# A change to a kernel

A Trainium2 kernel in Tile for eight cores. Each change is traced through the code before it is run; then its result is given, and at the end why.

## The inputs

From the reference program:

~~~python
kernel_name = 'mk_seq_postln_d1_jaxref_r4_bf6818'
~~~

The reference program's inputs, by name, type and shape, before any split over the cores:

~~~text
L0_attn_x: bfloat16 [4, 2048, 256]
L0_attn_Wqkv: bfloat16 [768, 256]
L0_attn_bqkv: bfloat16 [768]
L0_attn_Wpre: bfloat16 [16, 16]
L0_attn_Wpost: bfloat16 [16, 16]
L0_attn_Wout: bfloat16 [256, 256]
L0_attn_bout: bfloat16 [256]
L0_ffn_ln_gamma: bfloat16 [256]
L0_ffn_ln_beta: bfloat16 [256]
L0_ffn_mu: bfloat16 [256, 16, 16]
L0_ffn_scale: bfloat16 [1]
L0_ffn_w1: bfloat16 [16, 256, 64]
L0_ffn_b1: bfloat16 [16, 64]
L0_ffn_w2: bfloat16 [16, 64, 256]
L0_ffn_b2: bfloat16 [16, 256]
~~~

## The kernel

This version passes the check below.

~~~python
import contextlib
import ml_dtypes
import numpy as np
import concourse.bass as bass
from concourse import mybir
from concourse.kernels.custom_comms.operand import get_peer_info
from concourse.libnrt import ArmIdentity
BF = mybir.dt.bfloat16
F32 = mybir.dt.float32
ACT = mybir.ActivationFunctionType
ALU = mybir.AluOpType
AX = mybir.AxisListType.X
ENG = mybir.EngineType
POOL = mybir.EngineType.Pool
N = 2048
C = 256
OWN = 1024
NBLK = 8
NHB = 16
NSTEP = 128
LAG = 2
Z_LO, Z_HI, S_MAX2 = 1e-25, 1e30, 900.0
QK_SCALE = 0.25
LN_EPS = 1e-5
BATCH = ("core_a", "core_b")
def input_shard_spec():
    return {"L0_attn_x": (BATCH, None, None)}
def _peer(arm, rank):
    me = arm.logical
    to = next(
        k for k in (ArmIdentity(i, n=128) for i in range(128)) if k.logical == me - me % 8 + rank
    )
    return get_peer_info(arm.pa, to.pa)
def kernel(tc, ins, outs):
    nc = tc.nc
    nc_allow = nc.allow_low_precision(reason="bf16 operands")
    with nc_allow, nc.allow_non_contiguous_dma(reason="small weight layouts"):
        _body(tc, ins, outs)
def _body(tc, ins, outs):
    nc = tc.nc
    V, S, G, T = nc.vector, nc.scalar, nc.gpsimd, nc.tensor
    x = ins["L0_attn_x"]
    out = outs[0]
    pid = nc.partition_id()
    half = pid % 2
    bf = ml_dtypes.bfloat16
    inv = 1.0 / 10000.0 ** (np.arange(0, 16, 2, dtype=np.float32) / 16)
    fr = np.arange(N, dtype=np.float32)[None, :] * inv[:, None]
    cos_d = nc.inline_tensor(np.tile(np.cos(fr), (16, 1)).astype(bf), name="cos_t")
    sin_d = nc.inline_tensor(np.tile(np.sin(fr), (16, 1)).astype(bf), name="sin_t")
    p = np.arange(128)
    cst = np.zeros((128, 394), np.float32)
    cst[:, 392] = (p // 16) % 2 == 0
    cst[:, 393] = (p // 16) % 2 == 1
    cst[:, :128] = np.eye(128)
    cst[:, 128:136] = (p[:, None] % 8) == np.arange(8)[None, :]
    cst[:16, 136:264] = (p[None, :] // 8) == np.arange(16)[:, None]
    cst[:8, 264:392] = (p[None, :] // 16) == np.arange(8)[:, None]
    cst_d = nc.inline_tensor(cst.astype(bf), name="cst_t")
    st = contextlib.ExitStack()
    with st:
        cp = st.enter_context(tc.sbuf_pool(name="const", bufs=1))
        keep = st.enter_context(tc.sbuf_pool(name="keep", bufs=1))
        xs = keep.tile([128, 16, C], BF, name="xs")
        xv = x[0, :, :]
        cs = cp.tile([128, 394], BF, name="cs")
        wq = cp.tile([128, 6, C], BF, name="wq")
        brow = cp.tile([1, 512], BF, name="brow")
        bz = cp.tile([128, C], BF, name="bz")
        bv_b = cp.tile([128, C], BF, name="bv_b")
        onesb = cp.tile([128, 128], BF, name="onesb")
        V.memset(bz[:], 0.0)
        V.memset(onesb[:], 1.0)
        wpp = cp.tile([16, 32], BF, name="wpp")
        cos_s = keep.tile([128, N], BF, name="cos_s")
        sin_s = keep.tile([128, N], BF, name="sin_s")
        own, oth = half * OWN, OWN - half * OWN
        nc.sync.dma_start(out=cs[:], in_=cst_d[:, :])
        nc.scalar.dma_start(out=wq[:], in_=ins["L0_attn_Wqkv"][:, :].rearrange("(t p) c -> p t c", p=128))
        for k, (base, o) in enumerate(((own, 0), (own, 512), (oth, 0), (oth, 512))):
            eng = nc.sync if k % 2 == 0 else nc.scalar
            eng.dma_start(
                out=xs[:, k * 4 : (k + 1) * 4, :],
                in_=xv[bass.ds(base + o, 512), :].rearrange("(t p) c -> p t c", p=128),
            )
            if k == 0:
                nc.sync.dma_start(out=cos_s[:, 0:OWN], in_=cos_d[:, bass.ds(own, OWN)])
                nc.scalar.dma_start(out=sin_s[:, 0:OWN], in_=sin_d[:, bass.ds(own, OWN)])
        nc.sync.dma_start(out=cos_s[:, OWN:N], in_=cos_d[:, bass.ds(oth, OWN)])
        nc.scalar.dma_start(out=sin_s[:, OWN:N], in_=sin_d[:, bass.ds(oth, OWN)])
        G.dma_start(out=brow[:], in_=ins["L0_attn_bqkv"][0:512].unsqueeze(0))
        G.dma_start(out=wpp[:, 0:16], in_=ins["L0_attn_Wpre"][:, :].rearrange("g h -> h g"))
        G.dma_start(out=wpp[:, 16:32], in_=ins["L0_attn_Wpost"][:, :].rearrange("g h -> h g"))
        scl = cp.tile([128, 1], BF, name="scl")
        G.dma_start(out=scl[:], in_=ins["L0_ffn_scale"][:].partition_broadcast(128))
        G.dma_start(out=bv_b[:], in_=ins["L0_attn_bqkv"][512:768].partition_broadcast(128))
        G.dma_start(out=bz[0:1, :], in_=ins["L0_attn_bout"][:].unsqueeze(0))
        ident = cs[:, 0:128]
        mask8 = cs[:, 128:136]
        e16 = cs[0:16, 136:264]
        e8 = cs[0:8, 264:392]
        wo = cp.tile([128, 2, C], BF, name="wo")
        nc.sync.dma_start(out=wo[:], in_=ins["L0_attn_Wout"][:, :].rearrange("(t p) c -> p t c", p=128))
        vecs = cp.tile([128, 2, C], BF, name="vecs")
        for i, nm in enumerate(["L0_ffn_ln_gamma", "L0_ffn_ln_beta"]):
            G.dma_start(out=vecs[:, i, :], in_=ins[nm][:].partition_broadcast(128))
        gam_b, bet_b = (vecs[:, i, :] for i in range(2))
        mu = cp.tile([128, 2, C], BF, name="mu")
        G.dma_start(out=mu[:], in_=ins["L0_ffn_mu"][:, :, :].rearrange("(c p) e s -> p c (e s)", p=128))
        w1 = cp.tile([128, 2, 16, 64], BF, name="w1")
        for c in range(2):
            G.dma_start(
                out=w1[:, c], in_=ins["L0_ffn_w1"][:, c * 128 : (c + 1) * 128, :].rearrange("e p h -> p e h")
            )
        w2 = cp.tile([128, 8, C], BF, name="w2")
        G.dma_start(
            out=w2[:], in_=ins["L0_ffn_w2"][:, :, :].rearrange("e h d -> (e h) d").rearrange("(k p) d -> p k d", p=128)
        )
        b1r = cp.tile([8, 128], BF, name="b1r")
        G.dma_start(out=b1r[:], in_=ins["L0_ffn_b1"][:, :].rearrange("(k e) h -> k (e h)", e=2))
        b2r = cp.tile([8, 2, C], BF, name="b2r")
        G.dma_start(out=b2r[:], in_=ins["L0_ffn_b2"][:, :].rearrange("(c e) d -> e c d", c=2))
        kT = keep.tile([128, 2, N], BF, name="kT")
        qT = keep.tile([128, 2, OWN], BF, name="qT")
        vv = keep.tile([128, 16, C], BF, name="vv")
        xT = keep.tile([128, 2, N], BF, name="xT")
        x1a = xT[:].rearrange("p c n -> p (c n)").bitcast(F32).rearrange("p (b c) -> p b c", c=C)
        xn1 = keep.tile([128, NBLK, C + 1], BF, name="xn1")
        dsp = cos_s[:].rearrange("p (b c) -> p b c", c=C)
        cmb = sin_s[:].rearrange("p (b e n) -> p b e n", e=2, n=128)
        zc = keep.tile([128, NBLK], F32, name="zc")
        wT = cp.tile([128, 2, 2, 2, 16, 8], BF, name="wT")
        wvT = cp.tile([128, 2, C], BF, name="wvT")
        wpb = cp.tile([128, 32], BF, name="wpb")
        bqk = cp.tile([128, 4], F32, name="bqk")
        brp = cp.tile([1, 2, 2, 16, 8], BF, name="brp")
        wblk = cp.tile([128, 16, 8], BF, name="wblk")
        muu = cp.tile([128, 2, C], BF, name="muu")
        woT = cp.tile([128, 2, C], BF, name="woT")
        b1T = cp.tile([128, 8], F32, name="b1T")
        gamf = cp.tile([128, C], F32, name="gamf")
        mhalf = cp.tile([128, 2], F32, name="mhalf")
        epsc = cp.tile([128, 1], F32, name="epsc")
        onesf = cp.tile([128, 1], F32, name="onesf")
        part = keep.tile([128, 2, C + 2], F32, name="part")
        hbd = keep.tile([128, 8, 32], BF, name="hbd")
        zall = keep.tile([128, NSTEP], F32, name="zall")
        fl = keep.tile([128, NSTEP + 4], F32, name="fl")
        V.memset(mhalf[:], -0.5)
        V.memset(epsc[:], LN_EPS)
        hmask = cp.tile([128, 2], F32, name="hmask")
        cgam = cp.tile([128, 1], F32, name="cgam")
        V.memset(cgam[:], (1.0 + LN_EPS) ** -0.5)
        V.memset(onesf[:], 1.0)
        G.memset(xn1[:, :, C : C + 1], 1.0)
        G.memset(part[:, :, C + 1 : C + 2], 0.0)
        G.memset(hbd[:], 0.0)
        qp = st.enter_context(tc.sbuf_pool(name="qp", bufs=2))
        pp = st.enter_context(tc.sbuf_pool(name="pp", bufs=4))
        ap_ = st.enter_context(tc.sbuf_pool(name="ap", bufs=2))
        ep = st.enter_context(tc.sbuf_pool(name="ep", bufs=2))
        psL = st.enter_context(tc.psum_pool(name="psL", bufs=2))
        wu0 = ep.tile([128, 2, 512], BF, name="ta", bufs=2)
        V.memset(wu0[:], 0.0)
        psA = st.enter_context(tc.psum_pool(name="psA", bufs=2))
        psO = st.enter_context(tc.psum_pool(name="psO", bufs=1))
        psM = st.enter_context(tc.psum_pool(name="psM", bufs=1))
        def w_tr(t):
            pool, nm = (psM, "pm") if t % 2 else (psO, "oacc")
            ps = pool.tile([128, 2, 128], BF, name=nm)
            for c in range(2):
                T.transpose(ps[:, c, :], wq[:, t, c * 128 : (c + 1) * 128], ident)
            if t < 4:
                s_, hh = t // 2, (t % 2) * 8
                for c in range(2):
                    (V.tensor_copy if c == 0 else S.copy)(
                        wT[:, c, s_, :, hh : hh + 8, :],
                        ps[:, c, :].rearrange("p (h t d) -> p t h d", h=8, t=2),
                    )
            else:
                return lambda: S.copy(wvT[:, :, (t - 4) * 128 : (t - 3) * 128], ps[:])
        def x_tr(tg):
            ps = psL.tile([128, 2, 2, 128], BF, name="lg")
            for c in range(2):
                for t in range(2):
                    T.transpose(ps[:, c, t, :], xs[:, tg * 2 + t, c * 128 : (c + 1) * 128], ident)
            (V.tensor_copy if tg % 2 == 0 else S.copy)(
                xT[:, :, tg * 256 : (tg + 1) * 256], ps[:].rearrange("p c t n -> p c (t n)")
            )
        def proj_mm(s_, ch):
            rk = ep.tile([128, 2, 512], BF, name="rk", bufs=4)
            for t in range(2):
                ps = psA.tile([128, 512], F32, name="pa")
                for c in range(2):
                    T.matmul(
                        ps[:],
                        lhsT=wT[:, c, s_, t].rearrange("p h d -> p (h d)"),
                        rhs=xT[:, c, ch * 512 : (ch + 1) * 512],
                        start=c == 0,
                        stop=c == 1,
                    )
                S.activation(rk[:, t, :], ps[:], ACT.Identity, bias=bqk[:, s_ * 2 + t : s_ * 2 + t + 1])
            return rk
        def rope(rk, ch, dst, E, lo=0, hi=512):
            n = hi - lo
            sl = slice(ch * 512 + lo, ch * 512 + hi)
            ta = ep.tile([128, 2, 512], BF, name="ta", bufs=2)
            tb = ep.tile([128, 2, 512], BF, name="tb", bufs=2)
            V.tensor_tensor(
                out=ta[:, :, 0:n],
                in0=rk[:, :, lo:hi],
                in1=cos_s[:, sl].unsqueeze(1).to_broadcast([128, 2, n]),
                op=ALU.mult,
            )
            for t in range(2):
                E.tensor_tensor(out=tb[:, t, 0:n], in0=rk[:, 1 - t, lo:hi], in1=sin_s[:, sl], op=ALU.mult)
            V.tensor_tensor(out=dst[:, 0, sl], in0=ta[:, 0, 0:n], in1=tb[:, 0, 0:n], op=ALU.subtract)
            V.tensor_tensor(out=dst[:, 1, sl], in0=ta[:, 1, 0:n], in1=tb[:, 1, 0:n], op=ALU.add)
        qm, Pt, Wz, at, oacc, osb = {}, {}, {}, {}, {}, {}
        def qmix(qt, qsl, E, s0=0, s1=16):
            for c in range(2):
                E.tensor_tensor(
                    out=qt[:, c, s0:s1],
                    in0=qsl[:, c, s0 * 8 : s1 * 8]
                    .rearrange("p (s i) -> p s i", i=8)
                    .unsqueeze(2)
                    .to_broadcast([128, s1 - s0, 16, 8]),
                    in1=wpb[:, 0:16].unsqueeze(1).unsqueeze(3).to_broadcast([128, s1 - s0, 16, 8]),
                    op=ALU.mult,
                )
        def make_qmix(blk):
            qm[blk] = qp.tile([128, 2, 16, 16, 8], BF, name="qmix")
            qmix(qm[blk], qT[:, :, blk * 128 : (blk + 1) * 128], G)
        man = tc.manual_schedule(engines={ENG.PE, ENG.Activation, ENG.DVE, POOL})
        man.__enter__()
        wu = psL.tile([128, 512], F32, name="lg")
        for _ in range(9):
            T.matmul(wu[:], lhsT=wu0[:, 0, 0:128], rhs=wu0[:, 1], start=True, stop=True)
        for t in (0, 1):
            w_tr(t)
        x_tr(0)
        x_tr(1)
        for s_ in range(2):
            V.tensor_copy(
                brp[:, s_], brow[:, s_ * 256 : (s_ + 1) * 256].rearrange("o (h t d) -> o t h d", h=16, t=2)
            )
        ps = psM.tile([128, 512], F32, name="pm")
        for s_ in range(2):
            for t in range(2):
                k = 32 + s_ * 2 + t
                T.matmul(
                    ps[:, k : k + 1],
                    lhsT=brp[:, s_, t].rearrange("o h d -> o (h d)"),
                    rhs=onesb[0:1, 0:1],
                    start=True,
                    stop=True,
                )
        T.matmul(ps[:, 0:32], lhsT=e16, rhs=wpp[:], start=True, stop=True)
        V.tensor_copy(bqk[:], ps[:, 32:36])
        V.tensor_copy(hmask[:], cs[:, 392:394])
        V.tensor_copy(wpb[:], ps[:, 0:32])
        rk0 = proj_mm(0, 0)
        for t in (2, 3):
            w_tr(t)
        x_tr(2)
        x_tr(3)
        rk1 = proj_mm(1, 0)
        rope(rk0, 0, qT, V, 0, 128)
        qm[0] = qp.tile([128, 2, 16, 16, 8], BF, name="qmix")
        qmix(qm[0], qT[:, :, 0:128], V, 0, 2)
        x_tr(4)
        x_tr(5)
        rk2 = proj_mm(1, 1)
        rope(rk1, 0, kT, V)
        x_tr(6)
        x_tr(7)
        rk3 = proj_mm(1, 2)
        rope(rk2, 1, kT, G)
        wv_cp = [w_tr(4), w_tr(5)]
        rk4 = proj_mm(1, 3)
        for f in wv_cp:
            f()
        rope(rk3, 2, kT, V)
        rope(rk4, 3, kT, G)
        qmix(qm[0], qT[:, :, 0:128], G, 2, 4)
        for s0 in (4, 8, 12):
            qmix(qm[0], qT[:, :, 0:128], G, s0, s0 + 4)
        V.tensor_tensor(
            out=wblk[:],
            in0=wpb[:, 16:32].unsqueeze(2).to_broadcast([128, 16, 8]),
            in1=mask8.unsqueeze(1).to_broadcast([128, 16, 8]),
            op=ALU.mult,
        )
        def v_proj(j2, pool=psM, nm="pm"):
            ps = pool.tile([128, 2, C], F32, name=nm)
            for j in range(2):
                jc = j2 * 2 + j
                for c in range(2):
                    T.matmul(
                        ps[:, j],
                        lhsT=xT[:, c, jc * 128 : (jc + 1) * 128],
                        rhs=wvT[:, c, :],
                        start=c == 0,
                        stop=c == 1,
                    )
            V.tensor_tensor(
                out=vv[:, j2 * 2 : j2 * 2 + 2, :],
                in0=ps[:],
                in1=bv_b[:].unsqueeze(1).to_broadcast([128, 2, C]),
                op=ALU.add,
            )
        def prep_wout(os_):
            for o in os_:
                ps = psM.tile([128, 2, 128], BF, name="pm")
                for c in range(2):
                    T.transpose(ps[:, c, :], wo[:, o, c * 128 : (c + 1) * 128], ident)
                V.tensor_copy(woT[:, :, o * 128 : (o + 1) * 128], ps[:])
        mun = {}
        def prep_mu():
            ps = psM.tile([128, 2, 2, 128], BF, name="pm")
            for e in range(2):
                for c in range(2):
                    T.transpose(ps[:, e, c, :], mu[:, c, e * 128 : (e + 1) * 128], ident)
            muT = ep.tile([128, 2, C], F32, name="ta", bufs=2)
            V.tensor_copy(muT[:], ps[:].rearrange("p e c d -> p e (c d)"))
            nr = ep.tile([128, 4], F32, name="nr", bufs=1)
            sq = ep.tile([128, C], F32, name="jk", bufs=1)
            for e in range(2):
                S.activation(sq[:], muT[:, e], ACT.Square, accum_out=nr[:, e : e + 1])
            V.tensor_scalar(out=nr[:, 0:2], in0=nr[:, 0:2], scalar1=1e-24, scalar2=None, op0=ALU.max)
            G.tensor_tensor(out=nr[:, 0:2], in0=nr[:, 0:2], in1=mhalf[:], op=ALU.pow)
            G.tensor_tensor(out=nr[:, 2:4], in0=nr[:, 0:2], in1=scl[:].to_broadcast([128, 2]), op=ALU.mult)
            G.tensor_tensor(out=gamf[:], in0=gam_b, in1=cgam[:].to_broadcast([128, C]), op=ALU.mult)
            mun[0] = (muT, nr)
        def prep_mu2():
            muT, nr = mun[0]
            mub = ep.tile([128, 2, C], BF, name="mub", bufs=1)
            for e in range(2):
                V.tensor_scalar(
                    out=mub[:, e], in0=muT[:, e], scalar1=nr[:, 2 + e : 3 + e], scalar2=None, op0=ALU.mult
                )
            mun[1] = mub
        def prep_mu3():
            mub = mun[1]
            ps = psM.tile([128, 2, 2, 128], BF, name="pm")
            for c in range(2):
                for e in range(2):
                    T.transpose(ps[:, c, e, :], mub[:, e, c * 128 : (c + 1) * 128], ident)
            V.tensor_copy(muu[:], ps[:].rearrange("p c e n -> p c (e n)"))
        def prep_ffn2():
            ps = psM.tile([128, 128], BF, name="pm")
            T.transpose(ps[:, 0:8], b1r[:], ident[0:8, 0:8])
            V.tensor_copy(b1T[:], ps[:, 0:8])
        lt = {}
        def z_to_w(z):
            rz = pp.tile([128, 1], F32, name="rz")
            V.reciprocal(rz[:], z)
            wz = pp.tile([128, 128], BF, name="wz")
            V.tensor_scalar(
                out=wz[:], in0=wblk[:].rearrange("p g i -> p (g i)"), scalar1=rz[:], scalar2=None, op0=ALU.mult
            )
            return wz
        def qk_mm(dst, qt, s, q, cs_=(0, 1)):
            for c in cs_:
                T.matmul(
                    dst,
                    lhsT=qt[:, c, s].rearrange("p g i -> p (g i)"),
                    rhs=kT[:, c, q * 512 : (q + 1) * 512],
                    start=c == 0,
                    stop=c == 1,
                )
        def qk(n, q, c):
            blk, s = n // 16, n % 16
            if c == 0:
                if q == 0:
                    Pt[n] = pp.tile([128, N], BF, name="P")
                    Wz[n] = pp.tile([128, 2], F32, name="zz")
                if q % 2 == 0:
                    lt[0] = psL.tile([128, 1024], F32, name="lg")
            o = (q % 2) * 512
            qk_mm(lt[0][:, o : o + 512], qm[blk], s, q, (c,))
            if c == 0:
                return
            if q % 2 == 1:
                h = q // 2
                S.activation(
                    Pt[n][:, h * 1024 : (h + 1) * 1024],
                    lt[0][:],
                    ACT.Exp,
                    scale=QK_SCALE,
                    accum_out=Wz[n][:, h : h + 1],
                )
        def z_step(n):
            zz = Wz[n]
            V.tensor_tensor(out=zall[:, n : n + 1], in0=zz[:, 0:1], in1=zz[:, 1:2], op=ALU.add)
            Wz[n] = z_to_w(zall[:, n : n + 1])
        def post_mm(P, wz, a, s, jq, jls=(0, 1, 2, 3), act=False, pa=None):
            for jl in jls:
                if jl == 0:
                    lt[1] = psA.tile([128, 512], F32, name="pa") if pa is None else pa
                pa = lt[1]
                jc = jq * 4 + jl
                T.matmul(
                    pa[:, jl * 128 : (jl + 1) * 128],
                    lhsT=P[:, jc * 128 : (jc + 1) * 128],
                    rhs=wz[:],
                    start=True,
                    stop=True,
                )
                if jl == 3:
                    (S.copy if act else V.tensor_copy)(
                        a[:, jq * 4 : (jq + 1) * 4, :, s * 8 : (s + 1) * 8],
                        pa[:].rearrange("p (j g i) -> p j g i", j=4, g=16),
                    )
        def post(m, jq, jl):
            hb, s = m // 8, m % 8
            if s == 0 and jq == 0 and jl == 0:
                at[hb] = ap_.tile([128, 16, 16, 64], BF, name="at")
            k = (m - (NSTEP - 4)) * 4 + jq
            act = k in (0, 2, 6, 8) or (jq % 2 == 0 and (10 <= m < 15 or m >= 16 and m % 16 in (5, 6)))
            post_mm(Pt[m], Wz[m], at[hb], s, jq, (jl,), act)
        def av_mm(oa, a, jcs, lo=0, hi=64, off=0):
            for jc in jcs:
                for hp in range(8):
                    t, g = hp % 4, hp // 4
                    T.matmul(
                        oa[t * 32 : (t + 1) * 32, g, :, lo - off : hi - off],
                        lhsT=vv[:, jc, hp * 32 : (hp + 1) * 32],
                        rhs=a[:, jc, 2 * hp : 2 * hp + 2, lo:hi],
                        start=jc == 0 and g == 0,
                        stop=jc == 15 and g == 1,
                        tile_position=(0, t * 32),
                    )
        def av_out(oa, oT, o, n=64):
            tmp = ep.tile([128, 2, 64], F32, name="avt", bufs=1)
            V.tensor_scalar(out=tmp[:, :, 0:n], in0=oa[:, :, 0, :], scalar1=hmask[:, 0:1], scalar2=None, op0=ALU.mult)
            V.scalar_tensor_tensor(
                out=oT[:, :, o : o + n],
                in0=oa[:, :, 1, :],
                scalar=hmask[:, 1:2],
                in1=tmp[:, :, 0:n],
                op0=ALU.mult,
                op1=ALU.add,
            )
        def av_tile(hb):
            oacc[hb] = psO.tile([128, 2, 2, 64], F32, name="oacc")
            return oacc[hb]
        def av_end(hb):
            blk, b2 = hb // 2, hb % 2
            if b2 == 0:
                osb[blk] = ep.tile([128, 2, 128], BF, name="oT")
            av_out(oacc[hb], osb[blk], b2 * 64)
        def av(hb):
            av_mm(av_tile(hb), at[hb], range(0, 16))
            av_end(hb)
        def epilogue(oT, bsl, fb=None, tail=False):
            def at_blk(t):
                return t[:, bsl, :].rearrange("p o c -> p (o c)")
            py = psM.tile([128, C], F32, name="pm")
            T.matmul(py[:], lhsT=onesb[:], rhs=bz[:], start=True, stop=False)
            for c in range(2):
                T.matmul(py[:], lhsT=oT[:, c, :], rhs=woT[:, c, :], start=False, stop=c == 1)
            r = ep.tile([128, C], F32, name="r")
            V.tensor_tensor(out=r[:], in0=py[:], in1=at_blk(xs), op=ALU.add)
            mv = ep.tile([128, 16], F32, name="mv")
            V.bn_stats(mv[:, 0:6], r[:])
            V.bn_aggr(mv[:, 6:8], mv[:, 0:6])
            mean, var = mv[:, 6:7], mv[:, 7:8]
            for k, e in ((10, LN_EPS * LN_EPS / (1.0 + LN_EPS)), (11, LN_EPS)):
                V.tensor_scalar(out=mv[:, k : k + 1], in0=var, scalar1=e, scalar2=None, op0=ALU.add)
                G.tensor_tensor(out=mv[:, k : k + 1], in0=mv[:, k : k + 1], in1=mhalf[:, 0:1], op=ALU.pow)
            def x1_out():
                V.tensor_scalar(
                    out=at_blk(x1a), in0=r[:], scalar1=mean, scalar2=mv[:, 11:12], op0=ALU.subtract, op1=ALU.mult
                )
            t = ep.tile([128, C], F32, name="t")
            V.scalar_tensor_tensor(out=t[:], in0=r[:], scalar=mean, in1=gamf[:], op0=ALU.subtract, op1=ALU.mult)
            xn = xn1[:, bsl, 0:C].rearrange("p o c -> p (o c)")
            V.scalar_tensor_tensor(out=xn, in0=t[:], scalar=mv[:, 10:11], in1=bet_b, op0=ALU.mult, op1=ALU.add)
            yield
            yield
            pu = psM.tile([128, 2, 128], BF, name="pm")
            for c in range(2):
                T.transpose(pu[:, c, :], xn[:, c * 128 : (c + 1) * 128], ident)
            xuT = ep.tile([128, 2, 128], BF, name="xuT")
            V.tensor_copy(xuT[:], pu[:])
            jk = ep.tile([128, C], F32, name="jk", bufs=1)
            S.activation(jk[:], xn, ACT.Square, accum_out=mv[:, 12:13])
            V.tensor_scalar(out=mv[:, 13:14], in0=mv[:, 12:13], scalar1=1e-24, scalar2=None, op0=ALU.max)
            G.tensor_tensor(out=mv[:, 15:16], in0=mv[:, 13:14], in1=mhalf[:, 0:1], op=ALU.pow)
            if tail:
                x1_out()
            yield
            pl = psM.tile([128, C], F32, name="pm")
            for c in range(2):
                T.matmul(pl[:], lhsT=xuT[:, c, :], rhs=muu[:, c, :], start=c == 0, stop=c == 1)
            zcb = zc[:, bsl]
            if fb is None:
                ex = at_blk(dsp)
                S.activation(ex, pl[:], ACT.Exp, scale=mv[:, 15:16], accum_out=zcb)
            else:
                identf, lgT, nsl = fb
                lgn = ep.tile([128, C], F32, name="t")
                V.tensor_scalar(out=lgn[:], in0=pl[:], scalar1=mv[:, 15:16], scalar2=None, op0=ALU.mult)
                mx = ep.tile([128, 2], F32, name="mx")
                V.tensor_reduce(out=mx[:, 0:1], in_=lgn[:], axis=AX, op=ALU.max)
                V.tensor_scalar(out=mx[:, 1:2], in0=mx[:, 0:1], scalar1=-1.0, scalar2=None, op0=ALU.mult)
                exf = ep.tile([128, C], BF, name="exf")
                S.activation(exf[:], lgn[:], ACT.Exp, bias=mx[:, 1:2], accum_out=zcb)
                ex = exf[:]
                pt = psM.tile([128, 2, 128], F32, name="pm")
                for e in range(2):
                    T.transpose(pt[:, e, :], lgn[:, e * 128 : (e + 1) * 128], identf)
                V.tensor_copy(lgT[:, :, nsl], pt[:])
            yield
            pc = psM.tile([128, 2, 128], BF, name="pm")
            for e in range(2):
                T.transpose(pc[:, e, :], ex[:, e * 128 : (e + 1) * 128], ident)
            V.tensor_copy(cmb[:, bsl].rearrange("p o e n -> p (o e) n"), pc[:])
            yield
            if not tail:
                x1_out()
        epi = {}
        POSTS = {
            NSTEP - 2: ((0,), (1,), (2, 3), (4, 5)),
            NSTEP - 1: ((6,), (7,), (8, 9), (10, 11)),
        }
        def posts(n, q):
            if n in POSTS:
                return [(NSTEP - 4 + k // 4, k % 4) for k in POSTS[n][q]]
            return [(n - LAG, q)] if n >= LAG else []
        for n in range(NSTEP):
            if n % 16 == 4 and n // 16 + 1 < NBLK:
                make_qmix(n // 16 + 1)
            m = n - LAG
            for q in range(4):
                for k in range(2):
                    qk(n, q, k)
                for pm_, pq in posts(n, q):
                    for jl in range(4):
                        post(pm_, pq, jl)
                if n == 0 and q == 1:
                    v_proj(0)
                    v_proj(1, psO, "oacc")
                if n == 0 and q == 2:
                    v_proj(2, psA, "pa")
                    v_proj(3, psA, "pa")
                if q == 0 and 0 < n < NSTEP:
                    z_step(n - 1)
            if m >= 8 and m % 8 == 1:
                av(m // 8 - 1)
            if n == 1:
                rope(rk0, 0, qT, V, 128, 512)
                V.tensor_tensor(out=fl[:, NSTEP + 2 : NSTEP + 3], in0=scl[:], in1=scl[:], op=ALU.mult)
                V.tensor_scalar(
                    out=fl[:, NSTEP : NSTEP + 1],
                    in0=fl[:, NSTEP + 2 : NSTEP + 3],
                    scalar1=S_MAX2,
                    scalar2=None,
                    op0=ALU.is_le,
                )
            if 1 <= n < 5:
                v_proj(n + 3)
            if n == 8:
                man.__exit__(None, None, None)
                man = tc.manual_schedule(engines={ENG.PE})
                man.__enter__()
            if n == 10:
                prep_wout((0,))
            if n == 12:
                prep_wout((1,))
            if n == 13:
                prep_mu()
            if n == 15:
                prep_mu2()
            if n == 17:
                prep_mu3()
            if n == 34:
                prep_ffn2()
            if n == 11:
                rope(proj_mm(0, 1), 1, qT, V)
            if m >= 16 and m % 16 == 5:
                epi[0] = epilogue(osb[m // 16 - 1], bass.ds(m // 16 - 1, 1))
            if m >= 16 and 5 <= m % 16 < 11:
                next(epi[0], None)
        man.__exit__(None, None, None)
        man = tc.manual_schedule(engines={ENG.PE, ENG.DVE, ENG.Activation})
        man.__enter__()
        z_step(NSTEP - 1)
        V.tensor_scalar(out=fl[:, 0:NSTEP], in0=zall[:], scalar1=Z_LO, scalar2=None, op0=ALU.is_ge)
        V.scalar_tensor_tensor(
            out=fl[:, 0:NSTEP], in0=zall[:], scalar=Z_HI, in1=fl[:, 0:NSTEP], op0=ALU.is_le, op1=ALU.mult
        )
        V.tensor_reduce(out=fl[:, NSTEP + 1 : NSTEP + 2], in_=fl[:, 0 : NSTEP + 1], axis=AX, op=ALU.add)
        av_mm(av_tile(NHB - 1), at[NHB - 1], range(0, 10), 0, 56)
        lw = [psL.tile([128, 1024], F32, name="lg") for _ in range(2)]
        for jq in range(4):
            post_mm(
                Pt[NSTEP - 1],
                Wz[NSTEP - 1],
                at[NHB - 1],
                7,
                jq,
                act=jq % 2 == 0,
                pa=lw[jq - 2][:, 0:512] if jq >= 2 else None,
            )
        av_mm(oacc[NHB - 1], at[NHB - 1], range(10, 16), 0, 56)
        pf = psM.tile([128, 512], F32, name="pm")
        T.matmul(pf[0:1, 0:1], lhsT=fl[:, NSTEP + 1 : NSTEP + 2], rhs=onesf[:], start=True, stop=True)
        flag = ep.tile([1, 1], mybir.dt.int32, name="flag", bufs=1)
        av_out(oacc[NHB - 1][:, :, :, 0:56], osb[NBLK - 1], 64, 56)
        V.tensor_scalar(
            out=flag[:], in0=pf[0:1, 0:1], scalar1=128.0 * (NSTEP + 1) - 0.5, scalar2=None, op0=ALU.is_lt
        )
        ob8 = psA.tile([128, 512], F32, name="pa")
        ob8 = ob8[:, 0:32].rearrange("p (g a i) -> p g a i", g=2, a=2)
        av_mm(ob8, at[NHB - 1], range(0, 16), 56, 64, 56)
        av_out(ob8, osb[NBLK - 1], 120, 8)
        man.__exit__(None, None, None)
        def slot_mm(ps, e, bs):
            for b in bs:
                T.matmul(
                    ps[:, 0 : C + 1],
                    lhsT=dsp[:, b, e * 128 : (e + 1) * 128],
                    rhs=xn1[:, b, :],
                    start=b == 0,
                    stop=b == NBLK - 1,
                )
        def slot_out(ps, e):
            (V.tensor_copy if e == 0 else S.copy)(part[:, e, 0 : C + 1], ps[:, 0 : C + 1])
        man = tc.manual_schedule(engines={ENG.PE, ENG.DVE, ENG.Activation})
        man.__enter__()
        last = epilogue(osb[NBLK - 1], bass.ds(NBLK - 1, 1), tail=True)
        next(last)
        sl = [psL.tile([128, 1024], F32, name="lg") for _ in range(2)]
        for e in range(2):
            slot_mm(sl[e], e, range(NBLK - 1))
        next(last)
        next(last)
        fv = nc.values_load(flag[0:1, 0:1], min_val=0, max_val=1)
        next(last)
        next(last)
        for e in range(2):
            slot_mm(sl[e], e, (NBLK - 1,))
            slot_out(sl[e], e)
        for _ in last:
            pass
        man.__exit__(None, None, None)
        def fallback():
            identf = ep.tile([128, 128], F32, name="identf", bufs=1)
            V.tensor_copy(identf[:], ident)
            lgT = qp.tile([128, 2, OWN], F32, name="qmix")
            qt = qp.tile([128, 2, 16, 16, 8], BF, name="qmix")
            a = ap_.tile([128, 16, 16, 64], BF, name="at")
            with tc.For_i(0, NBLK, 1) as blk:
                qmix(qt, qT[:, :, bass.ds(blk * 128, 128)], G)
                ob = ep.tile([128, 2, 128], BF, name="oT")
                for s in range(16):
                    lgs = [psL.tile([128, 1024], F32, name="lg") for _ in range(2)]
                    mz = pp.tile([128, 8], F32, name="mz")
                    for h in range(2):
                        for q in range(2):
                            qk_mm(lgs[h][:, q * 512 : (q + 1) * 512], qt, s, h * 2 + q)
                        V.tensor_reduce(out=mz[:, h : h + 1], in_=lgs[h][:], axis=AX, op=ALU.max)
                    V.tensor_tensor(out=mz[:, 2:3], in0=mz[:, 0:1], in1=mz[:, 1:2], op=ALU.max)
                    V.tensor_scalar(out=mz[:, 3:4], in0=mz[:, 2:3], scalar1=-QK_SCALE, scalar2=None, op0=ALU.mult)
                    P = pp.tile([128, N], BF, name="P")
                    for h in range(2):
                        S.activation(
                            P[:, h * 1024 : (h + 1) * 1024],
                            lgs[h][:],
                            ACT.Exp,
                            scale=QK_SCALE,
                            bias=mz[:, 3:4],
                            accum_out=mz[:, 4 + h : 5 + h],
                        )
                    V.tensor_tensor(out=mz[:, 6:7], in0=mz[:, 4:5], in1=mz[:, 5:6], op=ALU.add)
                    wz = z_to_w(mz[:, 6:7])
                    for jq in range(4):
                        post_mm(P, wz, a, s % 8, jq)
                    if s % 8 == 7:
                        oa = psO.tile([128, 2, 2, 64], F32, name="oacc")
                        av_mm(oa, a, range(16))
                        av_out(oa, ob, s // 8 * 64)
                for _ in epilogue(ob, bass.ds(blk, 1), fb=(identf[:], lgT, bass.ds(blk * 128, 128))):
                    pass
            mcol = ep.tile([128, 2], F32, name="mx")
            V.tensor_reduce(out=part[:, :, C + 1], in_=lgT[:], axis=AX, op=ALU.max)
            V.tensor_scalar(out=mcol[:], in0=part[:, :, C + 1], scalar1=-1.0, scalar2=None, op0=ALU.mult)
            et = pp.tile([128, 2, OWN], BF, name="P")
            for e in range(2):
                S.activation(et[:, e], lgT[:, e], ACT.Exp, bias=mcol[:, e : e + 1])
            for b in range(NBLK):
                pt = psM.tile([128, 2, 128], BF, name="pm")
                for e in range(2):
                    T.transpose(pt[:, e, :], et[:, e, b * 128 : (b + 1) * 128], ident)
                V.tensor_copy(dsp[:, b, :], pt[:].rearrange("p e n -> p (e n)"))
            for e in range(2):
                ps = psL.tile([128, 1024], F32, name="lg")
                slot_mm(ps, e, range(NBLK))
                slot_out(ps, e)
        gath = ap_.tile([128, NBLK, 8, C], BF, name="at")
        with tc.If(fv > 0):
            fallback()
        peer = keep.tile([128, 2, C + 2], F32, name="peer")
        ob = xs[:, 8:16, :]
        outf = out[:, :, :].rearrange("b n c -> (b n) c")
        with tc.collective(
            replica_groups=[list(range(8))], shared_outs=[peer[:], gath[:]], sems=1 + NBLK
        ) as cc:
            sem_p, sem_g = cc.sems[0], cc.sems[1:]
            for arm in tc.SwitchCoreId([POOL], n=128):
                pi = _peer(arm, (arm.logical % 8) ^ 1)
                cc.remote_dma(
                    peer[:],
                    part[:],
                    remote_sem=sem_p,
                    pid=pi.peer_pid,
                    routing_id=pi.peer_routing_id,
                    dma_engine_mask=pi.peer_dma_mask,
                )
            cc.wait_inc(sem_p, 16, acquire=[peer[:]])
            mg = ep.tile([128, 6, 2], F32, name="mg", bufs=1)
            V.tensor_tensor(out=mg[:, 0], in0=peer[:, :, C + 1], in1=part[:, :, C + 1], op=ALU.subtract)
            V.tensor_scalar(out=mg[:, 1], in0=mg[:, 0], scalar1=-60.0, scalar2=60.0, op0=ALU.max, op1=ALU.min)
            S.activation(mg[:, 2], mg[:, 1], ACT.Exp)
            V.tensor_tensor(out=mg[:, 3], in0=peer[:, :, C], in1=mg[:, 2], op=ALU.mult)
            V.tensor_tensor(out=mg[:, 4], in0=mg[:, 3], in1=part[:, :, C], op=ALU.add)
            for e in range(2):
                V.scalar_tensor_tensor(
                    out=part[:, e, 0:C],
                    in0=peer[:, e, 0:C],
                    scalar=mg[:, 2, e : e + 1],
                    in1=part[:, e, 0:C],
                    op0=ALU.mult,
                    op1=ALU.add,
                )
                if e == 0:
                    V.reciprocal(mg[:, 5], mg[:, 4])
            si = ep.tile([128, 2, C], BF, name="t")
            S.activation(si[:, 0, :], part[:, 0, 0:C], ACT.Identity, scale=mg[:, 5, 0:1])
            V.tensor_scalar(
                out=si[:, 1, :], in0=part[:, 1, 0:C], scalar1=mg[:, 5, 1:2], scalar2=None, op0=ALU.mult
            )
            siT = ep.tile([128, 2, C], BF, name="siT", bufs=1)
            pt = psA.tile([128, 2, 2, 128], BF, name="pa")
            for e in range(2):
                for c in range(2):
                    T.transpose(pt[:, c, e, :], si[:, e, c * 128 : (c + 1) * 128], ident)
            V.tensor_copy(siT[:], pt[:].rearrange("p c e n -> p c (e n)"))
            ph = psM.tile([128, 8, 64], F32, name="pm")
            for k in range(8):
                for c in range(2):
                    T.matmul(
                        ph[:, k, 0:32],
                        lhsT=w1[:, c, 2 * k : 2 * k + 2, :].rearrange("p e h -> p (e h)"),
                        rhs=siT[:, c, k * 32 : (k + 1) * 32],
                        start=c == 0,
                        stop=c == 1,
                    )
            hs = ep.tile([128, 8, 32], F32, name="r")
            V.tensor_tensor(
                out=hs[:], in0=ph[:, :, 0:32], in1=b1T[:].unsqueeze(2).to_broadcast([128, 8, 32]), op=ALU.add
            )
            for a in range(2):
                S.activation(
                    hbd[a * 64 : (a + 1) * 64, :, a * 16 : (a + 1) * 16],
                    hs[a * 64 : (a + 1) * 64, :, a * 16 : (a + 1) * 16],
                    ACT.Gelu,
                )
            so = ep.tile([128, 2, C], BF, name="so", bufs=1)
            pso = [psA.tile([128, 512], F32, name="pa") for _ in range(2)]
            for e in range(2):
                T.matmul(pso[e][:, 0:C], lhsT=e8, rhs=b2r[:, e, :], start=True, stop=False)
            for e in range(2):
                ps = pso[e]
                for k in range(4):
                    T.matmul(
                        ps[k * 32 : (k + 1) * 32, 0:C],
                        lhsT=hbd[:, e * 4 + k, :],
                        rhs=w2[:, e * 4 + k, :],
                        start=False,
                        stop=True,
                        tile_position=(0, k * 32),
                    )
                (V.tensor_copy if e == 0 else S.copy)(so[:, e, :], ps[:, 0:C])
            rzc = ep.tile([128, NBLK], F32, name="rzc", bufs=1)
            V.reciprocal(rzc[:], zc[:])
            fw, fr = {}, {}
            def fin_a(b):
                w = fw[b] = ep.tile([128, 12], F32, name="fw", bufs=3)
                rr = fr[b] = ep.tile([128, C], F32, name="ta" if b % 2 else "tb", bufs=2)
                pool, nm = (psL, "lg") if b % 2 else (psA, "pa")
                ps = pool.tile([128, 512], F32, name=nm)
                for e in range(2):
                    T.matmul(ps[:, 0:C], lhsT=cmb[:, b, e, :], rhs=so[:, e, :], start=e == 0, stop=e == 1)
                V.scalar_tensor_tensor(
                    out=rr[:], in0=ps[:, 0:C], scalar=rzc[:, b : b + 1], in1=x1a[:, b, :], op0=ALU.mult, op1=ALU.add
                )
            def fin_s(b):
                w, rr = fw[b], fr[b]
                V.bn_stats(w[:, 0:6], rr[:])
                V.bn_aggr(w[:, 6:8], w[:, 0:6])
                S.activation(w[:, 8:9], w[:, 7:8], ACT.Sqrt, bias=epsc[:])
            def fin_b(b):
                w, rr = fw[b], fr[b]
                V.reciprocal(w[:, 9:10], w[:, 8:9])
                if b == 0:
                    V.tensor_scalar(
                        out=ob[:, b, :], in0=rr[:], scalar1=w[:, 6:7], scalar2=w[:, 9:10], op0=ALU.subtract, op1=ALU.mult
                    )
                else:
                    V.scalar_tensor_tensor(
                        out=w[:, 10:11], in0=w[:, 6:7], scalar=-1.0, in1=w[:, 9:10], op0=ALU.mult, op1=ALU.mult
                    )
                    S.activation(ob[:, b, :], rr[:], ACT.Identity, scale=w[:, 9:10], bias=w[:, 10:11])
                if b % 2 == 1:
                    nc.sync.dma_start(
                        out=outf[(b - 1) * 128 : (b + 1) * 128, :].rearrange("(t p) c -> p t c", p=128),
                        in_=ob[:, b - 1 : b + 1, :],
                    )
            with tc.manual_schedule(engines={ENG.DVE, ENG.Activation, ENG.PE}):
                for b in range(NBLK + 1):
                    if b < NBLK:
                        fin_a(b)
                    if b > 0:
                        fin_b(b - 1)
                    if b < NBLK:
                        fin_s(b)
            for arm in tc.SwitchCoreId([POOL], n=128):
                me = arm.logical % 8
                if me != 0:
                    pi = _peer(arm, 0)
                    for b in range(NBLK):
                        cc.remote_dma(
                            gath[:, b, me, :],
                            ob[:, b, :],
                            remote_sem=sem_g[b],
                            pid=pi.peer_pid,
                            routing_id=pi.peer_routing_id,
                            dma_engine_mask=pi.peer_dma_mask,
                        )
                else:
                    for b in range(NBLK):
                        inc = sum(_peer(arm, r).peer_dma_mask.bit_count() for r in range(1, 8))
                        cc.wait_inc(sem_g[b], inc, acquire=[gath[:, b]])
                        G.dma_start(
                            out=outf.rearrange("(r k p) c -> k p r c", r=8, p=128)[b, :, 1:8, :],
                            in_=gath[:, b, 1:8, :],
                        )
~~~

## The check

Each version is built for the chip and then run in the instruction-level simulator with its race detector on. The run must end, and the outputs must be finite and agree with the reference within bounds. A version can fail by a data race, a semaphore race, a deadlock, NaN or inf, wrong values, a read of memory that it has not written, or a refusal by the build. The simulator fills memory that was never written with NaN and refuses most reads of bytes that still belong to an earlier tile. Tile gives a tile its slot at its first write; tiles of one tag take their slots in the order in which the code first writes them, while other ready work may be reordered; a deadlock over slots is found when the kernel is built.

## Change 1, to the kernel above

~~~diff
--- before.py
+++ after.py
@@ -137,12 +137,19 @@
         wblk = cp.tile([128, 16, 8], BF, name="wblk")
         muu = cp.tile([128, 2, C], BF, name="muu")
         woT = cp.tile([128, 2, C], BF, name="woT")
-        b1T = cp.tile([128, 8], F32, name="b1T")
         gamf = cp.tile([128, C], F32, name="gamf")
         mhalf = cp.tile([128, 2], F32, name="mhalf")
         epsc = cp.tile([128, 1], F32, name="epsc")
         onesf = cp.tile([128, 1], F32, name="onesf")
-        part = keep.tile([128, 2, C + 2], F32, name="part")
+        part = keep.tile([128, 2 * C + 8], BF, name="part")
+        peer = keep.tile([128, 2 * C + 8], BF, name="peer")
+        def parts(t):
+            return (
+                t[:, 0 : 2 * C].rearrange("p (e c) -> p e c", e=2),
+                t[:, 2 * C : 2 * C + 8].bitcast(F32).rearrange("p (e k) -> p e k", k=2),
+            )
+        own_s, own_z = parts(part)
+        peer_s, peer_z = parts(peer)
         hbd = keep.tile([128, 8, 32], BF, name="hbd")
         zall = keep.tile([128, NSTEP], F32, name="zall")
         fl = keep.tile([128, NSTEP + 4], F32, name="fl")
@@ -153,7 +160,7 @@
         V.memset(cgam[:], (1.0 + LN_EPS) ** -0.5)
         V.memset(onesf[:], 1.0)
         G.memset(xn1[:, :, C : C + 1], 1.0)
-        G.memset(part[:, :, C + 1 : C + 2], 0.0)
+        G.memset(own_z[:, :, 1:2], 0.0)
         G.memset(hbd[:], 0.0)
         qp = st.enter_context(tc.sbuf_pool(name="qp", bufs=2))
         pp = st.enter_context(tc.sbuf_pool(name="pp", bufs=4))
@@ -347,10 +354,6 @@
                 for e in range(2):
                     T.transpose(ps[:, c, e, :], mub[:, e, c * 128 : (c + 1) * 128], ident)
             V.tensor_copy(muu[:], ps[:].rearrange("p c e n -> p c (e n)"))
-        def prep_ffn2():
-            ps = psM.tile([128, 128], BF, name="pm")
-            T.transpose(ps[:, 0:8], b1r[:], ident[0:8, 0:8])
-            V.tensor_copy(b1T[:], ps[:, 0:8])
         lt = {}
         def z_to_w(z):
             rz = pp.tile([128, 1], F32, name="rz")
@@ -417,7 +420,7 @@
             if s == 0 and jq == 0 and jl == 0:
                 at[hb] = ap_.tile([128, 16, 16, 64], BF, name="at")
             k = (m - (NSTEP - 4)) * 4 + jq
-            act = k in (0, 2, 6, 8) or (jq % 2 == 0 and (10 <= m < 15 or m >= 16 and m % 16 in (5, 6)))
+            act = k in (0, 2, 6, 8) or (jq % 2 == 0 and (m < 15 or m >= 16 and m % 16 in (5, 6)))
             post_mm(Pt[m], Wz[m], at[hb], s, jq, (jl,), act)
         def av_mm(oa, a, jcs, lo=0, hi=64, off=0):
             for jc in jcs:
@@ -513,6 +516,10 @@
                     T.transpose(pt[:, e, :], lgn[:, e * 128 : (e + 1) * 128], identf)
                 V.tensor_copy(lgT[:, :, nsl], pt[:])
             yield
+            if tail:
+                for e in range(2):
+                    slot_mm(sl[e], e, (NBLK - 1,))
+                    slot_out(sl[e], e)
             pc = psM.tile([128, 2, 128], BF, name="pm")
             for e in range(2):
                 T.transpose(pc[:, e, :], ex[:, e * 128 : (e + 1) * 128], ident)
@@ -575,8 +582,6 @@
                 prep_mu2()
             if n == 17:
                 prep_mu3()
-            if n == 34:
-                prep_ffn2()
             if n == 11:
                 rope(proj_mm(0, 1), 1, qT, V)
             if m >= 16 and m % 16 == 5:
@@ -627,7 +632,9 @@
                     stop=b == NBLK - 1,
                 )
         def slot_out(ps, e):
-            (V.tensor_copy if e == 0 else S.copy)(part[:, e, 0 : C + 1], ps[:, 0 : C + 1])
+            cp_ = V.tensor_copy if e == 0 else S.copy
+            cp_(own_s[:, e, :], ps[:, 0:C])
+            V.tensor_copy(own_z[:, e, 0:1], ps[:, C : C + 1])
         man = tc.manual_schedule(engines={ENG.PE, ENG.DVE, ENG.Activation})
         man.__enter__()
         last = epilogue(osb[NBLK - 1], bass.ds(NBLK - 1, 1), tail=True)
@@ -638,11 +645,6 @@
         next(last)
         next(last)
         fv = nc.values_load(flag[0:1, 0:1], min_val=0, max_val=1)
-        next(last)
-        next(last)
-        for e in range(2):
-            slot_mm(sl[e], e, (NBLK - 1,))
-            slot_out(sl[e], e)
         for _ in last:
             pass
         man.__exit__(None, None, None)
@@ -685,8 +687,8 @@
                 for _ in epilogue(ob, bass.ds(blk, 1), fb=(identf[:], lgT, bass.ds(blk * 128, 128))):
                     pass
             mcol = ep.tile([128, 2], F32, name="mx")
-            V.tensor_reduce(out=part[:, :, C + 1], in_=lgT[:], axis=AX, op=ALU.max)
-            V.tensor_scalar(out=mcol[:], in0=part[:, :, C + 1], scalar1=-1.0, scalar2=None, op0=ALU.mult)
+            V.tensor_reduce(out=own_z[:, :, 1], in_=lgT[:], axis=AX, op=ALU.max)
+            V.tensor_scalar(out=mcol[:], in0=own_z[:, :, 1], scalar1=-1.0, scalar2=None, op0=ALU.mult)
             et = pp.tile([128, 2, OWN], BF, name="P")
             for e in range(2):
                 S.activation(et[:, e], lgT[:, e], ACT.Exp, bias=mcol[:, e : e + 1])
@@ -702,7 +704,6 @@
         gath = ap_.tile([128, NBLK, 8, C], BF, name="at")
         with tc.If(fv > 0):
             fallback()
-        peer = keep.tile([128, 2, C + 2], F32, name="peer")
         ob = xs[:, 8:16, :]
         outf = out[:, :, :].rearrange("b n c -> (b n) c")
         with tc.collective(
@@ -721,51 +722,54 @@
                 )
             cc.wait_inc(sem_p, 16, acquire=[peer[:]])
             mg = ep.tile([128, 6, 2], F32, name="mg", bufs=1)
-            V.tensor_tensor(out=mg[:, 0], in0=peer[:, :, C + 1], in1=part[:, :, C + 1], op=ALU.subtract)
+            V.tensor_tensor(out=mg[:, 0], in0=peer_z[:, :, 1], in1=own_z[:, :, 1], op=ALU.subtract)
             V.tensor_scalar(out=mg[:, 1], in0=mg[:, 0], scalar1=-60.0, scalar2=60.0, op0=ALU.max, op1=ALU.min)
             S.activation(mg[:, 2], mg[:, 1], ACT.Exp)
-            V.tensor_tensor(out=mg[:, 3], in0=peer[:, :, C], in1=mg[:, 2], op=ALU.mult)
-            V.tensor_tensor(out=mg[:, 4], in0=mg[:, 3], in1=part[:, :, C], op=ALU.add)
-            for e in range(2):
-                V.scalar_tensor_tensor(
-                    out=part[:, e, 0:C],
-                    in0=peer[:, e, 0:C],
-                    scalar=mg[:, 2, e : e + 1],
-                    in1=part[:, e, 0:C],
-                    op0=ALU.mult,
-                    op1=ALU.add,
-                )
-                if e == 0:
-                    V.reciprocal(mg[:, 5], mg[:, 4])
-            si = ep.tile([128, 2, C], BF, name="t")
-            S.activation(si[:, 0, :], part[:, 0, 0:C], ACT.Identity, scale=mg[:, 5, 0:1])
-            V.tensor_scalar(
-                out=si[:, 1, :], in0=part[:, 1, 0:C], scalar1=mg[:, 5, 1:2], scalar2=None, op0=ALU.mult
-            )
+            V.tensor_tensor(out=mg[:, 3], in0=peer_z[:, :, 0], in1=mg[:, 2], op=ALU.mult)
+            V.tensor_tensor(out=mg[:, 4], in0=mg[:, 3], in1=own_z[:, :, 0], op=ALU.add)
+            V.reciprocal(mg[:, 5], mg[:, 4])
+            V.tensor_tensor(out=mg[:, 0], in0=mg[:, 5], in1=mg[:, 2], op=ALU.mult)
+            dg = [ep.tile([128, 2, 128], BF, name="xuT") for _ in range(2)]
+            for e in range(2):
+                S.activation(dg[e][:, 0], ident, ACT.Identity, scale=mg[:, 5, e : e + 1])
+                V.tensor_scalar(
+                    out=dg[e][:, 1], in0=ident, scalar1=mg[:, 0, e : e + 1], scalar2=None, op0=ALU.mult
+                )
             siT = ep.tile([128, 2, C], BF, name="siT", bufs=1)
-            pt = psA.tile([128, 2, 2, 128], BF, name="pa")
+            pt = [psA.tile([128, 512], F32, name="pa") for _ in range(2)]
             for e in range(2):
                 for c in range(2):
-                    T.transpose(pt[:, c, e, :], si[:, e, c * 128 : (c + 1) * 128], ident)
-            V.tensor_copy(siT[:], pt[:].rearrange("p c e n -> p c (e n)"))
-            ph = psM.tile([128, 8, 64], F32, name="pm")
+                    for k, src in ((0, own_s), (1, peer_s)):
+                        T.matmul(
+                            pt[c][:, e * 128 : (e + 1) * 128],
+                            lhsT=src[:, e, c * 128 : (c + 1) * 128],
+                            rhs=dg[e][:, k],
+                            start=k == 0,
+                            stop=k == 1,
+                        )
+            for c in range(2):
+                (V.tensor_copy if c == 0 else S.copy)(siT[:, c, :], pt[c][:, 0:C])
+            ph = psM.tile([128, 8, 32], F32, name="pm")
+            T.matmul(
+                ph[:],
+                lhsT=b1r[:],
+                rhs=ident[0:8, 0:8].unsqueeze(2).to_broadcast([8, 8, 32]),
+                start=True,
+                stop=False,
+            )
             for k in range(8):
                 for c in range(2):
                     T.matmul(
-                        ph[:, k, 0:32],
+                        ph[:, k, :],
                         lhsT=w1[:, c, 2 * k : 2 * k + 2, :].rearrange("p e h -> p (e h)"),
                         rhs=siT[:, c, k * 32 : (k + 1) * 32],
-                        start=c == 0,
+                        start=False,
                         stop=c == 1,
                     )
-            hs = ep.tile([128, 8, 32], F32, name="r")
-            V.tensor_tensor(
-                out=hs[:], in0=ph[:, :, 0:32], in1=b1T[:].unsqueeze(2).to_broadcast([128, 8, 32]), op=ALU.add
-            )
             for a in range(2):
                 S.activation(
                     hbd[a * 64 : (a + 1) * 64, :, a * 16 : (a + 1) * 16],
-                    hs[a * 64 : (a + 1) * 64, :, a * 16 : (a + 1) * 16],
+                    ph[a * 64 : (a + 1) * 64, :, a * 16 : (a + 1) * 16],
                     ACT.Gelu,
                 )
             so = ep.tile([128, 2, C], BF, name="so", bufs=1)
~~~

### Trace

1. The diff in order.
   - `part` becomes `[128, 520]` BF. `peer` moves up beside it in `keep` with the same shape. `parts` makes an `[128,2,256]` bf16 view and an `[128,2,2]` F32 view of each.
   - `b1T` and `prep_ffn2` go.
   - The memset moves to `own_z[:, :, 1:2]`.
   - `act` in `post` now also covers m 0..9 at even jq.
   - The last `slot_mm`/`slot_out` moves into the tail of `epilogue`, before `pc`.
   - `slot_out` writes two views.
   - The fallback's `part` columns become `own_z`.
   - The merge becomes matmuls with scaled identities `dg` (tag `xuT`) into two `pa` banks.
   - `ph` shrinks to `[128,8,32]` and takes its bias from a matmul. Tiles `si` (tag `t`) and `hs` (tag `r`) go.

2. Views. Elements 512..519 of bf16 start at byte 1024, a multiple of 4. Eight bf16 are 16 bytes, so four F32, split as e=2, k=2. The row is 520 bf16, or 260 F32, so the partition step stays whole. The views are formed before the first write, as `x1a` is from `xT`. Two 1040-byte tiles replace two of 2064 bytes, so space falls.

3. Is every byte of `part` written before `cc.remote_dma(peer[:], part[:])`? `own_s[:, e, :]` covers bytes 0..511 for e=0 and 512..1023 for e=1. `own_z[:, e, 0:1]` writes F32 words 0 and 2. The memset (or the fallback's `tensor_reduce`) writes words 1 and 3. All 1040 bytes are covered. On the receiving side `acquire=[peer[:]]` covers both views, and the wait stays at 16.

4. Does the low half of an F32 z, carried under a bf16 dtype, matter? Read as bf16, a random low half has exponent bits all ones about once in 256. The transfer has equal dtypes on both sides, so it is a byte copy with no cast. Every arithmetic read goes through the F32 view: `peer_z[:, :, 0]`, `own_z[:, :, 0]`. No compute instruction takes those bytes as bf16, since `own_s` and `peer_s` stop at element 512. Whether a finiteness test looks at a copy by its dtype is not in the printed lines; it remains a residue.

5. Tail order. Yields of `epilogue`: two after `xn`, one after `xuT`, one after `ex`, one after `cmb`. The first `next(last)` reaches yield 1. Then `sl` is bound and blocks 0..6 are multiplied. Two more `next` reach yield 3. `for _ in last` then runs `pl` and the Exp to yield 4, and after it `slot_mm(sl[e], e, (NBLK - 1,))`. The names `sl`, `slot_mm` and `slot_out` are closure names of `_body`, bound by then; the `sl` in `rope` is its own local. Block 7 of `dsp` is written by that Exp and `xn1` block 7 earlier. Each accumulation starts at b==0 and stops at b==7. `pc` goes to psM, another bank. The order is sound.

6. `slot_out` for e=1: `S.copy` and `V.tensor_copy` both read `sl[1]` in its first bank. The Trainium skill's page on PSUM says that even two reads from different engines on one bank and quadrant collide. Both go through one tile, and same-bank accesses by two engines within a tensor get ordered, so they run one after the other. For e=0 both copies are on VectorE.

7. `act` for m 0..9. At n=2 (m=0): `qk(2,0,*)`, then post jq=0, whose copy is now on ScalarE; `qk(2,1)`, then Exp of half 0; jq=1 copy on VectorE; `qk(2,2)`; jq=2 on ScalarE; `qk(2,3)`, then Exp of half 1. Under the manual schedule (to n=8) every engine follows this text order. Each copy waits only on matmuls earlier in the text, and `pa` slots are released by those copies. With all edges pointing backward in the text there is no cycle. At m=9, n=11, only PE is manual; the same form already ran for m=10..14. The destination slices of `at` are unchanged.

8. Merge values. `mg[:, 3] = peer_z*w`, `mg[:, 4]` adds own z, `mg[:, 5]` is its reciprocal, and `mg[:, 0] = mg5*mg2` overwrites a difference already consumed by `mg[:, 1]`. `dg[e][:, 0]` is diag(1/Z) and `dg[e][:, 1]` is diag(w/Z). The matmul gives out[d, n] = src[n, e, c*128+d]·scale[n], exactly the transposed merged slots. `siT[:, c, e*128+n]` keeps the old layout. There are extra bf16 roundings of the sums and the scales, each a relative 2^-9 at most, beside an `si` that was rounded to bf16 before. That is the scale of the other bf16 operands.

9. Accumulation bits in `pt[c]`. e=0 uses columns 0..127 and e=1 columns 128..255 of one bank. Text order for pt[0]: e0k0 (clears, writes), e0k1 (adds), e1k0 (clears the whole bank's bits, keeps data), e1k1 (adds). Group e=0 is finished by then. Could e1k0 be issued between e0k0 and e0k1, given that `dg[0][:, 1]` comes from VectorE and `dg[1][:, 0]` from ScalarE, and that no manual schedule holds here? That would turn the add into an overwrite, as the Trainium skill's PSUM page warns. Dependency tracking is per bank, and two TensorE accesses to one bank keep queue order in program sequence. That keeps e1k0 behind e0k1.

10. Slots: two `dg` tiles on tag `xuT`, bufs 2, same `[128,2,128]` BF size; the earlier holders are the epilogues, whose matmuls are done before. Two `pt` on `pa`, bufs 2; `pso` follows after both `siT` copies read them. Nothing in the chain needs a third slot.

11. Bias matmul: `b1r[:]` is `[8,128]`, rhs `[8,8,32]` with rhs[k',k,n]=δ(k',k), so out[(e h),k,n] = b1[2k+e,h], what `b1T` held. N=256 in 1024 bytes, one bank. start=True clears the bits and sets 256 columns on all four quadrants; the 16 later matmuls have start=False and add. Each k's last one has stop=True. A zero step along the moving operand's free dim is an ordinary element step. Gelu reads `ph` partitions a*64.. and columns a*16.., the old selection, and ScalarE may read PSUM.

12. Removed names: `b1T`, `hs` and `si` have no remaining reader. In the fallback `own_z[:, :, 1]` is F32 `[128,2]`, as before, and `slot_out` refills the rest of `part`.

13. Weighing. No step leads to a certain fault. The riskiest new access is the pair of groups sharing `pt[c]`; same-bank queue order on TensorE closes it. Smaller residues are a finiteness test on the mixed-dtype copy and the added bf16 rounding. The forecast is that the version passes.

Verdict before the run: it passes the check (chance of passing: 77 in 100).

### Result

The version produced NaN or inf.

~~~text
concourse.bass_interp.WorkerFailure: Worker process crashed during simulation: 1 (exit code 1), 2 (exit code 1), 3 (exit code 1), 6 (exit code 1), 8 (exit code 1)
Worker 1 raised bass_rust.NonfiniteError: part_170 has 1 nan elements, 0.0015024038461538462%
(The other workers' errors are in this exception's `raised`, and on stderr.)
~~~

## Why change 1 failed

Another version passed the same check. Against the failing version:

~~~diff
--- before.py
+++ after.py
@@ -141,12 +141,12 @@
         mhalf = cp.tile([128, 2], F32, name="mhalf")
         epsc = cp.tile([128, 1], F32, name="epsc")
         onesf = cp.tile([128, 1], F32, name="onesf")
-        part = keep.tile([128, 2 * C + 8], BF, name="part")
-        peer = keep.tile([128, 2 * C + 8], BF, name="peer")
+        part = keep.tile([128, C + 4], F32, name="part")
+        peer = keep.tile([128, C + 4], F32, name="peer")
         def parts(t):
             return (
-                t[:, 0 : 2 * C].rearrange("p (e c) -> p e c", e=2),
-                t[:, 2 * C : 2 * C + 8].bitcast(F32).rearrange("p (e k) -> p e k", k=2),
+                t[:, 0:C].bitcast(BF).rearrange("p (e c) -> p e c", e=2),
+                t[:, C : C + 4].rearrange("p (e k) -> p e k", k=2),
             )
         own_s, own_z = parts(part)
         peer_s, peer_z = parts(peer)
@@ -764,7 +764,7 @@
                         lhsT=w1[:, c, 2 * k : 2 * k + 2, :].rearrange("p e h -> p (e h)"),
                         rhs=siT[:, c, k * 32 : (k + 1) * 32],
                         start=False,
-                        stop=c == 1,
+                        stop=k == 7 and c == 1,
                     )
             for a in range(2):
                 S.activation(
~~~

The message counts one NaN in `part_170`, 0.0015024038461538462 %. That is 1 of 66,560 elements, and 128 × 520 = 66,560, so `part` was inspected whole, as bf16, its declared dtype.

Elements 0..511 are bf16 sums. Elements 512..519 are four F32 words per partition, and `V.tensor_copy(own_z[:, e, 0:1], ps[:, C : C + 1])` fills words 0 and 2. Read as bf16, the low half of such a word is arbitrary mantissa bits. About one pattern in 256 has an all-ones exponent, nearly always a NaN. Two words on 128 partitions give 256 tries per core, so roughly 63 % of cores should trip; five of eight workers failed. The inspected access is likely the send of `part[:]` in `cc.remote_dma`, the one printed access that takes those bytes as bf16; the message does not name it.

The deciding rule, a finiteness test in the dtype of the view that is read, fits the message: `part[:]` takes no bitcast, so its view is bf16. Declaring `part` and `peer` as `[128, C + 4]` F32 keeps the same 1,040 bytes. Two finite bf16 values read as one F32 are finite too, because the upper one supplies the exponent. This silences the check; no value changes. The other line that differs, `stop=k == 7 and c == 1`, only sets flags of matmuls into `ph`. It cannot touch the bytes of `part`, and the run does not tell whether it was needed.

On a chip only the checker objects: source and destination dtypes match, so the DMA copies bytes without a cast, and all arithmetic uses the F32 views.

The trace in hindsight. Step 4 reached the exact place and even the rate, "about once in 256", then set it aside: "Whether a finiteness test looks at a copy by its dtype is not in the printed lines; it remains a residue." The rate was never multiplied out. 128 partitions with two z words give 256 tries on each core and 2,048 over eight cores, so a hit was nearly certain if such a test exists. The check lists NaN or inf among the faults without limiting it to the outputs, and `cc.remote_dma(peer[:], part[:])` reads the whole tile as BF. Step 13 then ranked this as a "smaller" residue behind the PSUM groups.

Step 9 holds. Queue order between these TensorE accesses to one bank of one tile is program sequence, although no manual schedule covers that code; step 13 repeated it ("same-bank queue order on TensorE closes it"). The passing version keeps those lines.

Step 8's bound of "a relative 2^-9 at most" is half the true one: bf16 keeps eight significant bits, so one rounding can err by up to about 2^-8. The failure did not turn on it.

Step 2's sizes recount correctly, 1,040 bytes against 2,064.

To carry over. When a change packs F32 words into a tile declared bf16, look for any access that takes the whole tile under the declared dtype, and multiply the roughly 1-in-256 NaN pattern by the number of packed words on all cores.
